# Building the layer input state on ScalarE, moving the start-up loads to its queue, and widening the early layer-2 partial products to chunk 1

A Trainium2 kernel in raw Bass, reviewed for correctness before it was run.

## The reference

~~~python
import numpy as np
import jax
import jax.numpy as jnp
def _softmax(x, axis=-1):
    return jax.nn.softmax(x, axis=axis)
def _gelu(x):
    return jax.nn.gelu(x, approximate=True)
def _silu(x):
    return jax.nn.silu(x)
def _sigmoid(x):
    return jax.nn.sigmoid(x)
def _layernorm(x, axis=-1, eps=1e-5):
    m = jnp.mean(x, axis=axis, keepdims=True)
    v = jnp.var(x, axis=axis, keepdims=True)
    return (x - m) / jnp.sqrt(v + eps)
def _scatter_add(tgt, idx, src, axis=0):
    return tgt.at[idx].add(src)
def _segment_sum(src, seg, n):
    return jax.ops.segment_sum(src, seg, n)
kernel_name = 'mk_adj_resnorm_d2_adj_64_ac3c1c'
def setup_inputs(seed: int = 0):
    np.random.seed(seed)
    _w = jnp.asarray
    def _rec_inputs():
        import jax
        import jax.numpy as jnp
        _gk = jax.random.key(seed)
        x = 0.0002141 + 1 * jax.random.normal(jax.random.fold_in(_gk, 1), (4096, 64), jnp.float32)
        _w = (1.0 + jnp.arange(4096, dtype=jnp.float32)) ** -0.5
        _w = _w / _w.mean()
        _pij = jnp.clip(0.000976562 * _w[:, None] * _w[None, :], 0.0, 1.0)
        _a = jax.random.uniform(jax.random.fold_in(_gk, 2), (4096, 4096)) < _pij
        _a = jnp.logical_or(_a, jnp.eye(4096, dtype=bool))
        _af = _a.astype(jnp.float32)
        _af = _af * jax.random.uniform(jax.random.fold_in(_gk, 3), (4096, 4096), jnp.float32, 0.05, 1)
        adj = _af
        return x, adj
    x, adj = _rec_inputs()
    def _L0_gnn_setup():
        import jax, jax.numpy as jnp
        import numpy as np
        N, D = (12288, 64)
        def _ggc(x, adj, W, wih, whh, bih, bhh):
            m = adj @ (x @ W)
            gi = m @ wih.T + bih
            gh = x @ whh.T + bhh
            i_r, i_z, i_n = jnp.split(gi, 3, axis=-1)
            h_r, h_z, h_n = jnp.split(gh, 3, axis=-1)
            r = jax.nn.sigmoid(i_r + h_r)
            z = jax.nn.sigmoid(i_z + h_z)
            n = jnp.tanh(i_n + r * h_n)
            return (1.0 - z) * n + z * x
        key = jax.random.key(seed)
        ks = jax.random.split(key, 8)
        s = 1.0 / np.sqrt(D)
        return {'x': jax.random.normal(ks[0], (N, D), jnp.float32), 'adj': jax.random.uniform(ks[1], (N, N), jnp.float32), 'W1': jax.random.normal(ks[2], (D, D), jnp.float32) * s, 'wih1': jax.random.normal(ks[3], (3 * D, D), jnp.float32) * s, 'whh1': jax.random.normal(ks[4], (3 * D, D), jnp.float32) * s, 'bih1': jnp.zeros((3 * D,), jnp.float32), 'bhh1': jnp.zeros((3 * D,), jnp.float32), 'W2': jax.random.normal(ks[5], (D, D), jnp.float32) * s, 'wih2': jax.random.normal(ks[6], (3 * D, D), jnp.float32) * s, 'whh2': jax.random.normal(ks[7], (3 * D, D), jnp.float32) * s, 'bih2': jnp.zeros((3 * D,), jnp.float32), 'bhh2': jnp.zeros((3 * D,), jnp.float32)}
    _L0_gnn_all = _L0_gnn_setup()
    _L0_gnn_in = {k: v for k, v in _L0_gnn_all.items() if k in ('W1', 'wih1', 'whh1', 'bih1', 'bhh1', 'W2', 'wih2', 'whh2', 'bih2', 'bhh2', )}
    del _L0_gnn_all
    def _L1_gnn_setup():
        import jax, jax.numpy as jnp
        import numpy as np
        N, D_IN, D_OUT = (8192, 64, 64)
        MAX_NEIGH = 100
        DECAY = 0.5
        key = jax.random.key(seed)
        k1, k2, k3, k4 = jax.random.split(key, 4)
        stdv = 1.0 / np.sqrt(D_OUT)
        inputs = {'input': jax.random.normal(k1, (N, D_IN), dtype=jnp.float32), 'adj': jax.random.randint(k2, (N, N), 0, 2).astype(jnp.float32), 'weight': jax.random.uniform(k3, (D_IN, D_OUT), minval=-stdv, maxval=stdv, dtype=jnp.float32), 'bias': jax.random.uniform(k4, (D_OUT,), minval=-stdv, maxval=stdv, dtype=jnp.float32)}
        return inputs
    _L1_gnn_all = _L1_gnn_setup()
    _L1_gnn_in = {k: v for k, v in _L1_gnn_all.items() if k in ('weight', 'bias', )}
    del _L1_gnn_all
    return {
        "x": x,
        "adj": adj,
        "L0_gnn_W1": _L0_gnn_in["W1"],
        "L0_gnn_wih1": _L0_gnn_in["wih1"],
        "L0_gnn_whh1": _L0_gnn_in["whh1"],
        "L0_gnn_bih1": _L0_gnn_in["bih1"],
        "L0_gnn_bhh1": _L0_gnn_in["bhh1"],
        "L0_gnn_W2": _L0_gnn_in["W2"],
        "L0_gnn_wih2": _L0_gnn_in["wih2"],
        "L0_gnn_whh2": _L0_gnn_in["whh2"],
        "L0_gnn_bih2": _L0_gnn_in["bih2"],
        "L0_gnn_bhh2": _L0_gnn_in["bhh2"],
        "L1_gnn_weight": _L1_gnn_in["weight"],
        "L1_gnn_bias": _L1_gnn_in["bias"],
    }
def reference(x, adj, L0_gnn_W1, L0_gnn_wih1, L0_gnn_whh1, L0_gnn_bih1, L0_gnn_bhh1, L0_gnn_W2, L0_gnn_wih2, L0_gnn_whh2, L0_gnn_bih2, L0_gnn_bhh2, L1_gnn_weight, L1_gnn_bias):
    import jax
    import jax.numpy as jnp
    def _L0_gnn_ref(x, adj, W1, wih1, whh1, bih1, bhh1, W2, wih2, whh2, bih2, bhh2):
        import jax, jax.numpy as jnp
        import numpy as np
        N, D = (12288, 64)
        def _ggc(x, adj, W, wih, whh, bih, bhh):
            m = adj @ (x @ W)
            gi = m @ wih.T + bih
            gh = x @ whh.T + bhh
            i_r, i_z, i_n = jnp.split(gi, 3, axis=-1)
            h_r, h_z, h_n = jnp.split(gh, 3, axis=-1)
            r = jax.nn.sigmoid(i_r + h_r)
            z = jax.nn.sigmoid(i_z + h_z)
            n = jnp.tanh(i_n + r * h_n)
            return (1.0 - z) * n + z * x
        h = jax.nn.relu(_ggc(x, adj, W1, wih1, whh1, bih1, bhh1))
        return jax.nn.relu(_ggc(h, adj, W2, wih2, whh2, bih2, bhh2))
    def _L1_gnn_ref(input, adj, weight, bias):
        import jax, jax.numpy as jnp
        import numpy as np
        N, D_IN, D_OUT = (8192, 64, 64)
        MAX_NEIGH = 100
        DECAY = 0.5
        support = input @ weight
        mask = (adj != 0).astype(support.dtype)
        rank = jnp.cumsum(mask, axis=1)
        deg = rank[:, -1:]
        k = jnp.minimum(deg, float(MAX_NEIGH))
        pos = rank - (deg - k)
        w = mask * jnp.where(pos > 0, DECAY ** (k - pos), 0.0)
        out = w @ support + bias
        return out
    x = _layernorm(x + _L0_gnn_ref(x, adj, L0_gnn_W1, L0_gnn_wih1, L0_gnn_whh1, L0_gnn_bih1, L0_gnn_bhh1, L0_gnn_W2, L0_gnn_wih2, L0_gnn_whh2, L0_gnn_bih2, L0_gnn_bhh2), axis=-1)
    x = _layernorm(x + _L1_gnn_ref(x, adj, L1_gnn_weight, L1_gnn_bias), axis=-1)
    return x
_drawn_inputs = setup_inputs
def setup_inputs(seed=0):
    import zlib
    import numpy as np
    out = dict(_drawn_inputs(seed))
    spreads = {'L0_gnn_bih1': (0.0, 0.391),
     'L0_gnn_bhh1': (0.0, 0.636),
     'L0_gnn_bih2': (0.0, 0.1),
     'L0_gnn_bhh2': (0.0, 0.377)}
    factors = {}
    for name, (base, spread) in spreads.items():
        noise = np.random.default_rng([zlib.crc32(name.encode()), seed]).standard_normal(out[name].shape)
        drawn = base * np.exp(spread * noise) if base else spread * noise
        out[name] = jnp.asarray(drawn.astype(out[name].dtype))
    for name, factor in factors.items():
        out[name] = (out[name] * factor).astype(out[name].dtype)
    return out
~~~

## The kernel before

This version passed the check below.

Parts that the change does not touch are left out, as marked.

~~~python
from contextlib import ExitStack
import concourse.bass as bass
from concourse import mybir
F32 = mybir.dt.float32
BF16 = mybir.dt.bfloat16
F16 = mybir.dt.float16
U8 = mybir.dt.uint8
U16 = mybir.dt.uint16
I8 = mybir.dt.int8
I32 = mybir.dt.int32
U32 = mybir.dt.uint32
ALU = mybir.AluOpType
ACT = mybir.ActivationFunctionType
AX_X = mybir.AxisListType.X
P = 128
N = 4096
D = 64
CW = 512
NCH = N // CW
KT = CW // P
NT = N // P
NP = NT // 2
PW = 2 * CW
SLOTS = 7
NEIGH = 100
GUARD = NT // 2
EDGE_BIT = 7
CODE_ZERO = (1 << EDGE_BIT) + GUARD
CODE_SHIFT = 27
EXP_ONE = 1 << 23
EPS = 1e-5
ROOT = 0.125
SET_POOL = 14
HW = CW // 2
BLK = KT * CW
TRI = (0, 0, 2, 3, 4, 4, 5, 5)
KEPT = range(2, 5)
M2_BANK = {2: 2, 3: 1, 4: 2, 5: 3, 6: 1, 7: 2}
M2_AFTER = {4: 2, 6: 3, 7: 4}
BY_TURNS = [0, 8, 1, 9, 2, 10, 3, 11, 4, 12, 5, 13, 6, 14, 7, 15]
PAIRS = [list(range(NP)), list(range(NP)),
         [0, 4, 1, 5, 8, 9, 10, 11, 6, 12, 7, 13, 2, 14, 3, 15],
         [0, 8, 1, 9, 2, 10, 3, 11, 6, 12, 7, 13, 4, 14, 5, 15],
         BY_TURNS, BY_TURNS] + [[0, 10, 1, 11, 2, 12, 3, 13, 4, 14, 5, 6, 7, 15, 8, 9]] * 2
QUADS = [(slice(0, 2), slice(2, 4), slice(4, 6), slice(6, 8))] * 2 + \
    [(slice(0, 4, 2), slice(4, 6), slice(1, 4, 2), slice(6, 8))] + \
    [(slice(0, 2), slice(4, 6), slice(2, 4), slice(6, 8))] * 3 + \
    [(slice(0, 2), slice(5, 7), slice(2, 4), slice(4, 8, 3))] * 2
NEED = [(8, 12, 16)] * 2 + [(8, 15, 16)] * 4 + [(8, 13, 16)] * 2
TURN = [(0, 10), (0, 11), (0, 12), (0, 13), (1, 10), (1, 11), (1, 12), (0, 14), (0, 15),
        (1, 13), (1, 14), (1, 15)]
LOADS = [(b, q) for b in range(NCH) for q in PAIRS[b]] + [(NCH + s, q) for s, q in TURN] + \
        [(NCH + s, q) for s in range(2, NCH) for q in range(2 * TRI[NCH - 1 - s], NP)]
LOAD_AT = {pair: n for n, pair in enumerate(LOADS)}
USED = [1 + max(n for n, (g, q) in enumerate(LOADS) if g == step) for step in range(2 * NCH)]
COMBINE = (0, 0, 0, 0, 0, 0, 0, 0)
GATES, SIG, TT, TANH, NEWH, RELU, NODE, TO_MID = 2, 2, 4, 5, 5, 6, 8, 9
FOLD, TO_BF, COUNT, START = 1, 3, 5, 6
KEEP, KEEP_ADD, GUARD_AT = 9, 10, 10
EARLY = NCH - 2
CHAIN_EARLY = {6: {10: 1, 11: 1, 12: 1, 14: 1}, 7: {5: 1, 8: 1, 10: 1, 12: 1}}
BY_SIGN = {6: (8, 9, 11, 13, 14), 7: (1, 8, 9, 11, 13, 14)}
N_EARLY = sum(sum(n.values()) for n in CHAIN_EARLY.values())
ALONG_PAIRS = {1: 11, 2: 12, 3: 12, 4: 12, 5: 12, 6: 11}
FIRST = [NCH * NP, *(NCH * NP + len(TURN) + sum(ALONG_PAIRS[u] for u in range(1, t))
                     for t in range(1, NCH))]
STATE_AT = [FIRST[1] - 1, *(n + SLOTS for n in FIRST[1:NCH - 1]), len(LOADS)]
RES_AT = [FIRST[1], *(n + SLOTS + 3 for n in FIRST[1:NCH - 1]), len(LOADS)]
ALONG = 4
ORDER = [(t - 2, i) for t in range(2, 7) for i in range(ALONG)] + \
    [(0, 4), (1, 4), (2, 4), (3, 4), (4, 4), (5, 0), (5, 1), (5, 2), (5, 3),
     (0, 5), (1, 5), (2, 5), (3, 5), (6, 0), (6, 1), (6, 2), (6, 3), (5, 4), (6, 4), (4, 5),
     (7, 0), (7, 1), (7, 2), (7, 3), (7, 4), (5, 5), (6, 5), (7, 5)] + \
    [(j, 6) for j in range(NCH)] + [(j, 7) for j in range(NCH)]
GATES_END, NODES_END = [(0, 4), (0, 5)], [(3, 4), (3, 5)]
AT = {block: n for n, block in enumerate(ORDER)}
RING = 5 * ALONG
NODE_AT = {1: 5, 2: 3, 3: 3, 4: 3, 5: 3, 6: 3}
SHARE_AT = {t: (0, 0, 3, 3) for t in range(2, 7)}
AHEAD = [(0, 4), (1, 4), (0, 5), (2, 4), (1, 5), (3, 4), (2, 5), (4, 4), (3, 5)]
REST = [block for block in ORDER[RING:] if block not in AHEAD]
PLACES = ["w0", "w1"] + [f"s{i}" for i in range(SLOTS)] + ["m"] + [f"d{i}" for i in range(1, 10)]
AGAIN = ["w0", "w1", "m"] + [f"d{i}" for i in range(1, 10)]
PLACE = {block: ("w0", "w1", "x" if n < 3 * ALONG else "k")[n % 3]
# ... lines 85 to 87 left out
BY_DVE = [REST[n] for n in (4, 6, 8, 10, 12, 14, 15, 17, 18, 20, 22, 24, 26, 28, 30, 32, 34)]
BY_ACT = [(0, 0), (0, 1), (0, 2), (0, 3), (1, 0), (1, 1), (1, 2), AHEAD[0]] + \
# ... lines 90 to 93 left out
ACT_EXPANDS = {1: (0, 0, 3), 2: (1, 1, 3), 3: (1, 1, 4), 4: (1, 1, 4), 5: (1, 1, 4),
               6: (1, 1, 3), 7: (1, 1, 2), 8: (1, 1, 3)}
DVE_EXPANDS = {1: (0, 0, 0), 2: (0, 0, 0), 3: (0, 0, 0), 4: (0, 0, 0), 5: (0, 0, 0), 6: (0, 0, 0),
               7: (0, 0, 3), 8: (2, 1, 4)}
ACT_END = (1, 1, 1, 1, 1, 1, 1, 0)
DVE_END = (1, 1, 1, 1, 1, 1, 1, 0)
# ... lines 100 to 105 left out
PLACE_USED = {f"s{i}": 1 + max(n for n in range(len(LOADS)) if n % SLOTS == i)
# ... lines 107 to 109 left out
AT_BI, AT_BH, AT_BNI, AT_BNH = AT_WT + D, AT_WT + D + 4, AT_WT + D + 8, AT_WT + D + 10
CONSTS = AT_BNH + 2
OUT_ACT = (0, 2, 4)
def signed(n):
    return n % NP in BY_SIGN.get(n // NP, ())
def masks_before(n):
    by_sign = sum(signed(m) for m in range(n))
    return n - by_sign, by_sign
def tile_step(j, k):
    return 4 * j + 3 - k + (j > 3)
def chain_tiles(first, last):
    return [(n // KT, KT - 1 - n % KT) for n in range(first, last)]
def codes_count(j, k, late=True):
    n = KT * j + KT - 1 - k
    return n + 1 + (N_EARLY if late else 0)
CHAIN = [chain_tiles(*x) for x in ((0, 4), (4, 10), (10, 14), (14, 18), (18, 22), (22, 27), (27, 32),
                                   (32, 32), (32, 32))]
def build(nc, adj_t, x_t, x_pairs, w1, consts, bias, out):
    with ExitStack() as ctx:
        def sb(name, shape, dt):
            return ctx.enter_context(nc.sbuf_tensor(name, shape, dt))
        def sem(name):
            return ctx.enter_context(nc.semaphore(name))
        codes = sb("codes", [P, NCH * NCH * BLK], U8)
        stream = sb("stream", [P, SLOTS, PW], F32)
        y, ysq, o_n = [stream[:, 2 * i:2 * i + 2, :].rearrange("p s (b k d) -> p (s b) k d",
                                                               k=KT, d=D) for i in range(3)]
        s_in = sb("s_in", [P, NT * D], F32)
        x1b = s_in
        s_mid = sb("s_mid", [P, NT * D], F32)
        hx = sb("hx", [P, N // 2], F32)
        wexp = sb("wexp", [P, 2, BLK], BF16)
        sums = wexp[:, 0, :].bitcast(U16)
# ... lines 143 to 182 left out
        m_acc = [ctx.enter_context(nc.psum_tensor(f"m_acc{i}", [P, CW], F32)) for i in range(2)]
        rz_ps, n_ps = [ctx.enter_context(nc.psum_tensor(name, [P, CW], F32))
# ... lines 185 to 187 left out
        out_ps = [ctx.enter_context(nc.psum_tensor(f"out{i}", [P, CW], F32)) for i in range(4)]
# ... lines 189 to 194 left out
        def kept_part(b):
            half = slice((b % 2) * D, (b % 2 + 1) * D)
            other = slice((1 - b % 2) * D, (2 - b % 2) * D)
            return half, other, (b - KEPT[0]) // 2
        def state_of(g):
            return hx[:, bass.ts(g if g < NCH else 2 * NCH - 1 - g, HW)]
        def block(j, i):
# ... lines 202 to 220 left out
        def support(j):
# ... lines 222 to 227 left out
            return at.rearrange("p (k h d) -> p k h d", h=2, d=D)
        def edges(c, b, first, n):
            at = (c * NCH + b) * BLK + first * CW
            return codes[:, at:at + n * CW]
        def quads(b, which):
            return codes[:, :].bitcast(U16).rearrange(
                "p (c b e) -> p c b e", c=NCH, b=NCH)[:, which, b, :]
        def tile_edges(c, k, dt):
            at = c * NCH * BLK
            return codes[:, at:at + NCH * BLK].bitcast(dt).rearrange(
                "p (b k i) -> p b k i", b=NCH, k=KT)[:, :, k, :]
        def running(n, dt):
            return run[n % 2][:, :].bitcast(dt).rearrange("p (b i) -> p b i", b=NCH)
        def halves(ps):
            return ps[:, :].rearrange("p (k h d) -> p k h d", h=2, d=D)
        def x1b_nodes(i):
            return x1b[:, i * KT * D:(i + 1) * KT * D].rearrange("p (k d) -> p k d", d=D)
        x_in = [sem(f"x_in{i}") for i in range(NCH)]
        w1_in, consts_loaded = sem("w1_in"), sem("consts_loaded")
        adj_in = [sem(f"adj_in{i}") for i in range(SLOTS)]
        pair_used, mask_made, sum_made = sem("pair_used"), sem("mask_made"), sem("sum_made")
        signs_read, squares_made = sem("signs_read"), sem("squares_made")
        s_bf_made, count_done, start_made = sem("s_bf_made"), sem("count_done"), sem("start_made")
        guarded, run_made, codes_made = sem("guarded"), sem("run_made"), sem("codes_made")
        xw_done, xw_copied = sem("xw_done"), sem("xw_copied")
        high_copied, m_ready = sem("high_copied"), sem("m_ready")
        m2_copied, m2_kept = sem("m2_copied"), sem("m2_kept")
        state_in, gates_done = sem("state_in"), sem("gates_done")
        rz_made = sem("rz_made")
        t_made, n_made, d_made, h_made = sem("t_made"), sem("n_made"), sem("d_made"), sem("h_made")
        node_done, s_mid_made = sem("node_done"), sem("s_mid_made")
        x_c_in, sq_made, sums_of_sq = sem("x_c_in"), sem("sq_made"), sem("sums_of_sq")
        var_made, rstd_made, x1_made = sem("var_made"), sem("rstd_made"), sem("x1_made")
        bias_centred, x1b_made = sem("bias_centred"), sem("x1b_made")
        sup_high, sup_made = sem("sup_high"), sem("sup_made")
        by_act, by_dve, block_done = sem("by_act"), sem("by_dve"), sem("block_done")
        half_made, y_made = sem("half_made"), sem("y_made")
        o_by_act, o_by_dve = sem("o_by_act"), sem("o_by_dve")
        out_stored = sem("out_stored")
        set_pool, set_dve, scale_made = sem("set_pool"), sem("set_dve"), sem("scale_made")
        w_max_made, bound_done = sem("w_max_made"), sem("bound_done")
        w_s_done, w_s_made, to_sup_done = sem("w_s_done"), sem("w_s_made"), sem("to_sup_done")
        to_sup_made = sem("to_sup_made")
        blk = ctx.enter_context(nc.Block())
        @blk.sync
        def _(sp):
            def load_x(c):
                at = slice(c * HW, (c + 1) * HW)
                sp.dma_start(hx[:, at], x_pairs[:, at]).then_inc(x_in[c], 16)
            def load(n):
                g, q = LOADS[n]
                if n >= SLOTS:
                    sp.wait_ge(pair_used, n - SLOTS + 1)
                    if n - SLOTS < NCH * NP:
                        by_dve, by_sign = masks_before(n - SLOTS + 1)
                        if signed(n - SLOTS):
                            sp.wait_ge(signs_read, by_sign)
                        else:
                            sp.wait_ge(mask_made, by_dve)
                sp.dma_start(stream[:, n % SLOTS, :], adj_t[g if g < NCH else 2 * NCH - 1 - g, q])\
                    .then_inc(adj_in[n % SLOTS], 16)
            def state1(g):
                if g > 0:
                    sp.wait_ge(gates_done, g)
                sp.dma_start(mx[D:P, :], x_t[:, bass.ts(g, CW)]).then_inc(state_in, 16)
            def state2(s):
                ch, g = NCH - 1 - s, NCH + s
                sp.wait_ge(gates_done, g)
                if s == 0:
                    sp.wait_ge(h_made, NCH)
                for e in range(2):
                    sp.dma_start(mx[D:P, e * HW:(e + 1) * HW],
                                 state_of(g)[e * D:(e + 1) * D, :]).then_inc(state_in, 16)
            def load_res(s):
                ch, g = NCH - 1 - s, NCH + s
                if s > 0:
                    sp.wait_ge(h_made, g)
                sp.dma_start(x_res[:, :], x_pairs[:, bass.ts(ch, HW)]).then_inc(x_c_in, 16)
            sp.dma_start(w_1[:, :], w1).then_inc(w1_in, 16)
            load_x(0)
            for b in range(NCH):
                for q in range(NP):
                    if q == NP - 1:
                        state1(b)
                    load(b * NP + q)
                    if b == 0 and q % 2 == 0 and q < NP - 2:
                        load_x(q // 2 + 1)
                    if b == 0 and q == 4:
                        sp.dma_start(const[:, :], consts).then_inc(consts_loaded, 16)
                        sp.dma_start(bias_b[:, :, :].rearrange("p k d -> p (k d)"), bias).then_inc(consts_loaded, 16)
            for n in range(NCH * NP, len(LOADS)):
                load(n)
                for s in range(NCH):
                    if n == STATE_AT[s]:
                        state2(s)
                    if n == RES_AT[s]:
                        load_res(s)
            state2(NCH - 1)
            load_res(NCH - 1)
            for i in range(NCH):
                if i in OUT_ACT:
                    sp.wait_ge(o_by_act, OUT_ACT.index(i) + 1)
                else:
                    sp.wait_ge(o_by_dve, i + 1 - sum(a < i for a in OUT_ACT))
                sp.dma_start(out[NCH - 1 - i], o_n[:, i]).then_inc(out_stored, 16)
            sp.wait_ge(out_stored, 16 * NCH)
        @blk.tensor
        def _(pe):
            def x_w1(c):
                pe.wait_ge(x_in[c], 16)
                if c == 0:
                    pe.wait_ge(w1_in, 16)
                if c >= 2:
                    pe.wait_ge(xw_copied, c - 1)
                for k in range(2):
                    last = nc.tensor.matmul((rz_ps, n_ps)[c % 2][:, k * P:(k + 1) * P],
                                            hx[:, (c * 2 + k) * P:(c * 2 + k + 1) * P],
                                            w_1[:, :], start=True, stop=True)
                last.then_inc(xw_done, 1)
            def pair(n, q, state, to, start, stop):
                for u in range(2):
                    t = 2 * q + u
                    last = nc.tensor.matmul(to[D * u:D * (u + 1), :], state[:, t * D:(t + 1) * D],
                                            stream[:, n % SLOTS, u * CW:(u + 1) * CW],
                                            start=start[u], stop=stop)
                return last
            def product1(b, q):
                n = LOAD_AT[b, q]
                pe.wait_ge(adj_in[n % SLOTS], 16 * (n // SLOTS + 1))
                last = pair(n, q, s_in, m_acc[b % 2], [q == PAIRS[b][0]] * 2, q == PAIRS[b][-1])
                twice = [p for p in PAIRS[b] if p < 2 * TRI[b]]
                if q in twice:
                    first = q == twice[0]
                    pe.wait_ge(s_mid_made, q // 2 + 1)
                    if first:
                        if b == 5:
                            pe.wait_ge(to_sup_made, 4)
                        if b in M2_AFTER:
                            pe.wait_ge(m2_kept, KEPT.index(M2_AFTER[b]) + 1)
                    last = pair(n, q, s_mid, m2_bank(b), [first] * 2, q == twice[-1] and b in KEPT)
                last.then_inc(pair_used, 1)
            def product2(s, q):
                g, ch = NCH + s, NCH - 1 - s
# ... lines 371 to 373 left out
                if first:
                    pe.wait_ge(m_ready, {3: NCH, 4: NCH - 1}.get(s, s + 7))
                    if ch in KEPT:
                        half, _, at = kept_part(ch)
                        pe.wait_ge(m2_kept, len(KEPT))
                        nc.tensor.matmul(acc_bank(g)[half, :], ident2[half, :], kept[half, at, :],
                                         start=True, stop=False)
                pe.wait_ge(adj_in[n % SLOTS], 16 * (n // SLOTS + 1))
                starts = [first and not (ch in KEPT and ch % 2 == u) for u in range(2)]
                pair(n, q, s_mid, acc_bank(g), starts, n == USED[g] - 1).then_inc(pair_used, 1)
            def count(b):
                pe.wait_ge(s_bf_made, b + 1)
                if b >= 1:
                    pe.wait_ge(start_made, b)
                nc.tensor.matmul(count_ps[:, :], tri[:, :], s_bf[:, :],
                                 start=True, stop=True).then_inc(count_done, 1)
            def gates(g):
                layer = g // NCH
                pe.wait_ge(m_ready, g + 1)
                pe.wait_ge(state_in, 16 * (g + 1) if g < NCH else 16 * NCH + 32 * (g - NCH + 1))
                if g > 0:
                    pe.wait_ge(h_made, g)
                    if layer == 0 or g == NCH:
                        pe.wait_ge(s_mid_made, g)
                    else:
                        pe.wait_ge(x1_made, g - NCH)
                for part, to in enumerate((rz_ps, n_ps)):
                    for e in range(2):
                        nc.tensor.matmul(to[e * D:(e + 1) * D, 0:HW],
                                         w_rz[layer][:, part * D:(part + 1) * D],
                                         mx[:, e * HW:(e + 1) * HW], start=True, stop=True)
                for e in range(2):
                    for part, to in enumerate((rz_ps, n_ps)):
                        rows = slice((1 - part) * D, (2 - part) * D)
                        last = nc.tensor.matmul(to[e * D:(e + 1) * D, HW:CW],
                                                w_n[layer][rows, part * D:(part + 1) * D],
                                                mx[rows, e * HW:(e + 1) * HW],
                                                start=True, stop=True)
                last.then_inc(gates_done, 1)
            def node(g):
                layer = g // NCH
                pe.wait_ge(h_made, g + 1)
                if layer:
                    pe.wait_ge(to_sup_made, 4)
# ... lines 418 to 485 left out
            for n, (s, q) in enumerate(TURN):
# ... lines 487 to 491 left out
                if n == 5:
                    node(NCH - 1)
            def chunk2(t, first):
                gates(NCH + t - 1)
                for n in range(ALONG_PAIRS[t] + 1):
# ... lines 497 to 513 left out
        def _(act):
            def high(g):
                act.wait_ge(pair_used, USED[g])
                if g > 0:
                    act.wait_ge(m_ready, g)
                if g - 1 in KEPT:
                    act.wait_ge(m2_kept, KEPT.index(g - 1) + 1)
                nc.scalar.activation(m_high[0:D, :], acc_bank(g)[D:P, :], ACT.Copy)\
                    .then_inc(high_copied, 1)
            def keep_copy(b):
                half, other, _ = kept_part(b)
                act.wait_ge(pair_used, USED[b])
                act.wait_ge(m_ready, b + 1)
                nc.scalar.activation(m_high[half, :], m2_bank(b)[other, :], ACT.Copy)\
                    .then_inc(m2_copied, 1)
            def sign_mask(b, q):
                n, p = b * NP + q, PAIRS[b][q]
                to = edges(p // 2, b, 2 * (p % 2), 2)
                act.wait_ge(adj_in[n % SLOTS], 16 * (n // SLOTS + 1))
                nc.scalar.activation(to.bitcast(I8), stream[:, n % SLOTS, :], ACT.Sign)\
                    .then_inc(signs_read, 1)
                act.wait_ge(signs_read, masks_before(n)[1] + 1)
                nc.scalar.activation(to, to.bitcast(I8), ACT.Square).then_inc(squares_made, 1)
            def to_bf(b):
                act.wait_ge(sum_made, 6 * (b + 1))
                if b > 0:
                    act.wait_ge(count_done, b)
                nc.scalar.activation(s_bf[:, :], sums[:, 0:CW // 2].bitcast(U8), ACT.Copy)\
                    .then_inc(s_bf_made, 1)
            def sigmoids(g):
                layer = g // NCH
                for part in range(2):
                    act.wait_ge(gates_done, g + 1)
                    if g > 0:
                        act.wait_ge(d_made, 3 * g)
                    nc.scalar.activation(rz[:, bass.ts(part, HW)], (r_ps, z_ps)[part], ACT.Sigmoid,
                                         bias=b_rz[:, 2 * layer + part:2 * layer + part + 1])\
                        .then_inc(rz_made, 1)
            def tanh(g):
                layer = g // NCH
                act.wait_ge(t_made, 2 * (g + 1))
                nc.scalar.activation(n_g[:, :], t_n[:, :], ACT.Tanh,
                                     bias=b_ni[:, layer:layer + 1]).then_inc(n_made, 1)
            def relu(g):
                act.wait_ge(d_made, 3 * (g + 1))
                nc.scalar.activation(state_of(g), t_n[:, :], ACT.Relu).then_inc(h_made, 1)
            def to_s_mid(c):
                act.wait_ge(node_done, c + 1)
                nc.scalar.activation(s_mid[:, bass.ts(c, KT * D)], node_ps[:, 0:KT * D], ACT.Copy)\
                    .then_inc(s_mid_made, 1)
            def start_run(b):
                act.wait_ge(count_done, b + 1)
                nc.scalar.activation(run[0][:, bass.ts(b, CW)], count_ps[:, :], ACT.Relu,
                                     bias=start_bias[:, :]).then_inc(start_made, 1)
            def square(s):
                act.wait_ge(node_done, NCH + s + 1)
                if s > 0:
                    act.wait_ge(sums_of_sq, s)
                nc.scalar.activation(sq[:, :, :], halves(node_ps)[:, :, 0, :], ACT.Square,
                                     scale=ROOT).then_inc(sq_made, 1)
            def split_high(s):
                act.wait_ge(x1_made, s + 1)
                if s == 2:
                    act.wait_ge(block_done, AT[0, 3] + 1)
                if s == 6:
                    act.wait_ge(pair_used, len(LOADS))
                nc.scalar.activation(support(s)[:, :, 0, :], sup_f, ACT.Copy).then_inc(sup_high, 1)
            def expand(j, i):
                act.wait_ge(codes_made, codes_count(j, 0))
                if place_free((j, i)):
                    act.wait_ge(block_done, place_free((j, i)))
                if PLACE[j, i] in PLACE_USED:
                    act.wait_ge(pair_used, PLACE_USED[PLACE[j, i]])
                nc.scalar.activation(weights(j, i).bitcast(U16), block(j, i), ACT.Relu,
                                     bias=code_bias[:, :], scale=float(P)).then_inc(by_act, 1)
            act.wait_ge(set_pool, SET_POOL)
            act.wait_ge(set_dve, 3)
            for b in range(1, NCH):
                for q in range(NP):
                    if q == 0:
                        high(b - 1)
                    if q == SIG:
                        sigmoids(b - 1)
                    if q == TO_BF:
                        to_bf(b - 1)
                    if q == TANH:
                        tanh(b - 1)
                    if q == RELU:
                        relu(b - 1)
                    if q == START:
                        start_run(b - 1)
                    if q == TO_MID:
                        to_s_mid(b - 1)
                    if q == KEEP and b - 1 in KEPT:
                        keep_copy(b - 1)
                    if signed(b * NP + q):
                        sign_mask(b, q)
            high(NCH - 1)
            to_bf(NCH - 1)
            sigmoids(NCH - 1)
            tanh(NCH - 1)
            relu(NCH - 1)
            start_run(NCH - 1)
            to_s_mid(NCH - 1)
            high(NCH)
            made = 0
            def expand_next(n):
                nonlocal made
                for _ in range(n):
                    expand(*BY_ACT[made])
                    made += 1
            for t in range(1, NCH + 1):
                g = NCH + t - 1
                before_square, before_split, after = ACT_EXPANDS[t]
                sigmoids(g)
                tanh(g)
                if t < NCH:
                    high(g + 1)
                expand_next(before_square)
                square(t - 1)
                expand_next(before_split)
                split_high(t - 1)
                expand_next(after)
            for i in range(NCH):
                act.wait_ge(y_made, i + 1)
                nc.scalar.activation(ysq[:, i], y[:, i], ACT.Square, scale=ROOT)\
                    .then_inc(sq_made, 1)
                expand_next(ACT_END[i])
                if i - 2 in OUT_ACT:
                    b = i - 2
                    act.wait_ge(rstd_made, NCH + b + 1)
                    for k in range(KT):
                        last = nc.scalar.activation(o_n[:, b, k, :], y[:, b, k, :],
# ... lines 647 to 678 left out
        def _(dve):
            def xw_copy(c):
                dve.wait_ge(xw_done, c + 1)
                at = s_in[:, c * KT * D:(c + 1) * KT * D]
                nc.vector.tensor_copy(
                    at.rearrange("p (h k d) -> p k h d", h=2, k=2),
                    (rz_ps, n_ps)[c % 2][:, 0:KT * D].rearrange("p (k h d) -> p k h d", h=2, k=2))\
                    .then_inc(xw_copied, 1)
            def weight_max():
                dve.wait_ge(consts_loaded, 16 * 2)
                nc.vector.tensor_reduce(w_max[0:D, 0:1], w_t[0:D, :], AX_X, ALU.max,
                                        apply_absolute_value=True).then_inc(w_max_made, 1)
            def constants():
                dve.wait_ge(bound_done, 1)
                nc.vector.tensor_scalar(w_max[:, 1:2], spare_ps[:, 0:1], 2.0 ** -100, None,
                                        ALU.max).then_inc(set_dve, 1)
# ... lines 695 to 706 left out
                dve.wait_ge(set_dve, 5)
                nc.vector.tensor_scalar(centre_s[:, :], centre[:, :], w_max[:, 3:4], 2.0 ** 7,
                                        ALU.mult, ALU.mult).then_inc(scale_made, 1)
                nc.vector.tensor_scalar(unscale[:, :], w_max[:, 2:3], 2.0 ** (CODE_SHIFT - 7),
                                        None, ALU.mult).then_inc(set_dve, 1)
            def centre_bias():
                nc.vector.tensor_reduce(stat[:, 0, :], bias_b[:, :, :], AX_X, ALU.add)\
                    .then_inc(bias_centred, 1)
                dve.wait_ge(bias_centred, 1)
                nc.vector.tensor_scalar(stat[:, 1, :], stat[:, 0, :], -1.0 / D, None, ALU.mult)\
                    .then_inc(bias_centred, 1)
                dve.wait_ge(bias_centred, 2)
                nc.vector.tensor_tensor(bias_b[:, :, :], bias_b[:, :, :],
                                        stat[:, 1, :].unsqueeze(2).to_broadcast([P, KT, D]),
                                        ALU.add).then_inc(bias_centred, 1)
            def mask(b, q):
                n, p = b * NP + q, PAIRS[b][q]
                dve.wait_ge(adj_in[n % SLOTS], 16 * (n // SLOTS + 1))
                nc.vector.tensor_scalar(edges(p // 2, b, 2 * (p % 2), 2), stream[:, n % SLOTS, :],
                                        0.0, None, ALU.not_equal).then_inc(mask_made, 1)
            def sum_quads(b, part):
# ... lines 728 to 745 left out
            def guard(late):
                dve.wait_ge(start_made, NCH if late else EARLY)
                at = run[0][:, EARLY * CW:] if late else run[0][:, 0:EARLY * CW]
                nc.vector.tensor_scalar(at.bitcast(U16), at.bitcast(U16), float(GUARD * 257),
                                        None, ALU.add).then_inc(guarded, 1)
            def chain(j, k, late=True):
# ... lines 752 to 754 left out
                if n == 0:
                    dve.wait_ge(guarded, 2 if late else 1)
                if i > 1:
                    dve.wait_ge(run_made, i - 1 + (j > 3))
# ... lines 759 to 772 left out
            def keep_add(b):
                half, _, at = kept_part(b)
                dve.wait_ge(m2_copied, KEPT.index(b) + 1)
                nc.vector.tensor_tensor(kept[half, at, :], m2_bank(b)[half, :], m_high[half, :],
                                        ALU.add).then_inc(m2_kept, 1)
            def combine(g):
                dve.wait_ge(pair_used, USED[g])
                dve.wait_ge(high_copied, g + 1)
                if g > 0:
                    dve.wait_ge(gates_done, g)
                nc.vector.tensor_tensor(mx[0:D, :], acc_bank(g)[0:D, :], m_high[0:D, :], ALU.add)\
                    .then_inc(m_ready, 1)
            def n_input(g):
                layer = g // NCH
                dve.wait_ge(rz_made, 2 * g + 1)
                dve.wait_ge(gates_done, g + 1)
                if g > 0:
                    dve.wait_ge(h_made, g)
                nc.vector.scalar_tensor_tensor(t_n[:, :], nh_ps, b_nh[:, layer:layer + 1],
                                               r_g, ALU.add, ALU.mult).then_inc(t_made, 1)
# ... lines 793 to 796 left out
            def new_h(g):
                dve.wait_ge(rz_made, 2 * g + 2)
                dve.wait_ge(t_made, 2 * g + 2)
                nc.vector.tensor_tensor(zh, state_of(g), z_g, ALU.mult).then_inc(d_made, 1)
                dve.wait_ge(n_made, g + 1)
                nc.vector.scalar_tensor_tensor(t_n[:, :], z_g, -1.0, n_g[:, :], ALU.add, ALU.mult)\
# ... lines 803 to 805 left out
            def residual(g):
# ... lines 807 to 809 left out
                nc.vector.scalar_tensor_tensor(h_c[:, :], t_n[:, :], 0.0, x_res[:, :],
                                               ALU.max, ALU.add).then_inc(h_made, 1)
            early = 0
            xw_copy(0)
            for b in range(NCH):
                for q in range(NP):
                    if b > 0 and q == COMBINE[b]:
                        combine(b - 1)
                    if not signed(b * NP + q):
                        mask(b, q)
                    if b == 0 and q % 2 == 1 and q < NP - 1:
                        xw_copy(q // 2 + 1)
                    if q + 1 in NEED[b]:
                        sum_quads(b, NEED[b].index(q + 1))
                    if b == 0 and q == 9:
                        weight_max()
                    if b == 0 and q == 13:
                        constants()
                        centre_bias()
                    if b > 0:
                        if q == FOLD:
                            fold_sums(b - 1)
                        if q == TT:
                            n_input(b - 1)
                        if q == NEWH:
                            new_h(b - 1)
                        if q == KEEP_ADD and b - 1 in KEPT:
                            keep_add(b - 1)
                    if b == EARLY and q == GUARD_AT:
                        guard(False)
                    if b in CHAIN_EARLY and q in CHAIN_EARLY[b]:
                        for _ in range(CHAIN_EARLY[b][q]):
                            chain(*chain_tiles(early, early + 1)[0], False)
# ... lines 843 to 882 left out
            def expand(j, i):
# ... lines 884 to 886 left out
                if PLACE[j, i] in PLACE_USED:
                    dve.wait_ge(pair_used, PLACE_USED[PLACE[j, i]])
                nc.vector.tensor_scalar(weights(j, i).bitcast(U16), block(j, i), float(P),
                                        -float(P * CODE_ZERO), ALU.mult, ALU.add)\
# ... lines 891 to 951 left out
def kernel(x, adj, L0_gnn_W1, L0_gnn_wih1, L0_gnn_whh1, L0_gnn_bih1, L0_gnn_bhh1, L0_gnn_W2,
# ... lines 953 to 961 left out
    for i, (wih, whh, bi, bh) in enumerate((
# ... lines 963 to 969 left out
        for e in range(2):
            rows = slice(e * D, (e + 1) * D)
            for part in range(2):
                consts[rows, AT_BI + 2 * i + part] = bi[part * D:(part + 1) * D]
                consts[rows, AT_BH + 2 * i + part] = bh[part * D:(part + 1) * D]
            consts[rows, AT_BNI + i], consts[rows, AT_BNH + i] = bi[P:3 * D], bh[P:3 * D]
    for e in range(2):
        consts[e * D:(e + 1) * D, AT_W2 + e * D:AT_W2 + (e + 1) * D] = L0_gnn_W2
    consts[0:D, AT_WT:AT_WT + D] = np.asarray(L1_gnn_weight).T
    w1 = np.zeros((P, P), np.float32)
    w1[0:D, 0:D] = w1[D:P, D:P] = L0_gnn_W1
    arrays = {
        "adj_t": adj_t,
        "x_t": np.ascontiguousarray(nodes),
        "x_pairs": np.ascontiguousarray(
            nodes.reshape(D, NCH, 2, 2 * P).transpose(2, 0, 1, 3)).reshape(P, N // 2),
        "w1": w1,
        "consts": consts,
        "bias": np.tile(np.asarray(L1_gnn_bias), (P, KT)),
    }
    nc = bacc.Bacc("TRN2", target_bir_lowering=False, num_devices=1, dynamic_dma_scratch_size=1024)
    aps = {name: nc.dram_tensor(f"in_{name}", a.shape, mybir.dt.from_np(a.dtype),
                                kind="ExternalInput").ap() for name, a in arrays.items()}
    out = nc.dram_tensor("out_nodes", (N, D), F32, kind="ExternalOutput").ap()
    build(nc, out=out.rearrange("(p c k) d -> c p k d", k=KT, p=P), **aps)
    r = run_bass_kernel_spmd(nc, [{f"in_{name}": a for name, a in arrays.items()}], core_ids=[0])
    return r.results[0]["out_nodes"]
~~~

## The change

The change takes the per-chunk state loads off the Sync queue. ScalarE now copies each chunk of `hx` into the lower half of `mx`, so `x_t` and the layer-2 state DMAs disappear. The start-up loads are grouped and issued from ScalarE, the bias load moves to the end of chunk 4's loads, and its centring moves to chunk 5. Chunk 1 also computes its part of layer 2 during the first pass and parks it in `kept`, which removes two adjacency loads from the second pass.

~~~diff
--- before.py
+++ after.py
@@ -32,40 +32,43 @@
 ROOT = 0.125
 SET_POOL = 14
 HW = CW // 2
 BLK = KT * CW
-TRI = (0, 0, 2, 3, 4, 4, 5, 5)
-KEPT = range(2, 5)
-M2_BANK = {2: 2, 3: 1, 4: 2, 5: 3, 6: 1, 7: 2}
-M2_AFTER = {4: 2, 6: 3, 7: 4}
+TRI = (0, 1, 2, 3, 4, 4, 5, 5)
+KEPT = range(1, 5)
+M2_BANK = {1: 1, 2: 2, 3: 1, 4: 2, 5: 3, 6: 1, 7: 2}
+M2_AFTER = {3: 1, 4: 2, 6: 3, 7: 4}
 BY_TURNS = [0, 8, 1, 9, 2, 10, 3, 11, 4, 12, 5, 13, 6, 14, 7, 15]
-PAIRS = [list(range(NP)), list(range(NP)),
+PAIRS = [list(range(NP)), [2, 4, 3, 5, 8, 9, 10, 11, 6, 12, 7, 13, 0, 14, 1, 15],
          [0, 4, 1, 5, 8, 9, 10, 11, 6, 12, 7, 13, 2, 14, 3, 15],
          [0, 8, 1, 9, 2, 10, 3, 11, 6, 12, 7, 13, 4, 14, 5, 15],
          BY_TURNS, BY_TURNS] + [[0, 10, 1, 11, 2, 12, 3, 13, 4, 14, 5, 6, 7, 15, 8, 9]] * 2
-QUADS = [(slice(0, 2), slice(2, 4), slice(4, 6), slice(6, 8))] * 2 + \
+QUADS = [(slice(0, 2), slice(2, 4), slice(4, 6), slice(6, 8)),
+         (slice(1, 3), slice(4, 6), slice(0, 4, 3), slice(6, 8))] + \
     [(slice(0, 4, 2), slice(4, 6), slice(1, 4, 2), slice(6, 8))] + \
     [(slice(0, 2), slice(4, 6), slice(2, 4), slice(6, 8))] * 3 + \
     [(slice(0, 2), slice(5, 7), slice(2, 4), slice(4, 8, 3))] * 2
-NEED = [(8, 12, 16)] * 2 + [(8, 15, 16)] * 4 + [(8, 13, 16)] * 2
+NEED = [(8, 12, 16)] + [(8, 15, 16)] * 5 + [(8, 13, 16)] * 2
 TURN = [(0, 10), (0, 11), (0, 12), (0, 13), (1, 10), (1, 11), (1, 12), (0, 14), (0, 15),
         (1, 13), (1, 14), (1, 15)]
 LOADS = [(b, q) for b in range(NCH) for q in PAIRS[b]] + [(NCH + s, q) for s, q in TURN] + \
         [(NCH + s, q) for s in range(2, NCH) for q in range(2 * TRI[NCH - 1 - s], NP)]
 LOAD_AT = {pair: n for n, pair in enumerate(LOADS)}
 USED = [1 + max(n for n, (g, q) in enumerate(LOADS) if g == step) for step in range(2 * NCH)]
+X_IN = ((0, 1), (1, 2), (2, 4), (4, 8))
+X_PART = [n for n, (first, end) in enumerate(X_IN) for _ in range(first, end)]
+BIAS_AT = 5
 COMBINE = (0, 0, 0, 0, 0, 0, 0, 0)
 GATES, SIG, TT, TANH, NEWH, RELU, NODE, TO_MID = 2, 2, 4, 5, 5, 6, 8, 9
 FOLD, TO_BF, COUNT, START = 1, 3, 5, 6
 KEEP, KEEP_ADD, GUARD_AT = 9, 10, 10
 EARLY = NCH - 2
 CHAIN_EARLY = {6: {10: 1, 11: 1, 12: 1, 14: 1}, 7: {5: 1, 8: 1, 10: 1, 12: 1}}
 BY_SIGN = {6: (8, 9, 11, 13, 14), 7: (1, 8, 9, 11, 13, 14)}
 N_EARLY = sum(sum(n.values()) for n in CHAIN_EARLY.values())
-ALONG_PAIRS = {1: 11, 2: 12, 3: 12, 4: 12, 5: 12, 6: 11}
+ALONG_PAIRS = {1: 11, 2: 12, 3: 12, 4: 11, 5: 11, 6: 11}
 FIRST = [NCH * NP, *(NCH * NP + len(TURN) + sum(ALONG_PAIRS[u] for u in range(1, t))
                      for t in range(1, NCH))]
-STATE_AT = [FIRST[1] - 1, *(n + SLOTS for n in FIRST[1:NCH - 1]), len(LOADS)]
 RES_AT = [FIRST[1], *(n + SLOTS + 3 for n in FIRST[1:NCH - 1]), len(LOADS)]
 ALONG = 4
 ORDER = [(t - 2, i) for t in range(2, 7) for i in range(ALONG)] + \
     [(0, 4), (1, 4), (2, 4), (3, 4), (4, 4), (5, 0), (5, 1), (5, 2), (5, 3),
@@ -123,9 +126,9 @@
     n = KT * j + KT - 1 - k
     return n + 1 + (N_EARLY if late else 0)
 CHAIN = [chain_tiles(*x) for x in ((0, 4), (4, 10), (10, 14), (14, 18), (18, 22), (22, 27), (27, 32),
                                    (32, 32), (32, 32))]
-def build(nc, adj_t, x_t, x_pairs, w1, consts, bias, out):
+def build(nc, adj_t, x_pairs, w1, consts, bias, out):
     with ExitStack() as ctx:
         def sb(name, shape, dt):
             return ctx.enter_context(nc.sbuf_tensor(name, shape, dt))
         def sem(name):
@@ -241,19 +244,19 @@
         def halves(ps):
             return ps[:, :].rearrange("p (k h d) -> p k h d", h=2, d=D)
         def x1b_nodes(i):
             return x1b[:, i * KT * D:(i + 1) * KT * D].rearrange("p (k d) -> p k d", d=D)
-        x_in = [sem(f"x_in{i}") for i in range(NCH)]
-        w1_in, consts_loaded = sem("w1_in"), sem("consts_loaded")
+        x_in = [sem(f"x_in{i}") for i in range(len(X_IN))]
+        w1_in, consts_loaded, bias_in = sem("w1_in"), sem("consts_loaded"), sem("bias_in")
         adj_in = [sem(f"adj_in{i}") for i in range(SLOTS)]
         pair_used, mask_made, sum_made = sem("pair_used"), sem("mask_made"), sem("sum_made")
         signs_read, squares_made = sem("signs_read"), sem("squares_made")
         s_bf_made, count_done, start_made = sem("s_bf_made"), sem("count_done"), sem("start_made")
         guarded, run_made, codes_made = sem("guarded"), sem("run_made"), sem("codes_made")
         xw_done, xw_copied = sem("xw_done"), sem("xw_copied")
         high_copied, m_ready = sem("high_copied"), sem("m_ready")
         m2_copied, m2_kept = sem("m2_copied"), sem("m2_kept")
-        state_in, gates_done = sem("state_in"), sem("gates_done")
+        state_made, gates_done = sem("state_made"), sem("gates_done")
         rz_made = sem("rz_made")
         t_made, n_made, d_made, h_made = sem("t_made"), sem("n_made"), sem("d_made"), sem("h_made")
         node_done, s_mid_made = sem("node_done"), sem("s_mid_made")
         x_c_in, sq_made, sums_of_sq = sem("x_c_in"), sem("sq_made"), sem("sums_of_sq")
@@ -270,11 +273,8 @@
         to_sup_made = sem("to_sup_made")
         blk = ctx.enter_context(nc.Block())
         @blk.sync
         def _(sp):
-            def load_x(c):
-                at = slice(c * HW, (c + 1) * HW)
-                sp.dma_start(hx[:, at], x_pairs[:, at]).then_inc(x_in[c], 16)
             def load(n):
                 g, q = LOADS[n]
                 if n >= SLOTS:
                     sp.wait_ge(pair_used, n - SLOTS + 1)
@@ -285,45 +285,24 @@
                         else:
                             sp.wait_ge(mask_made, by_dve)
                 sp.dma_start(stream[:, n % SLOTS, :], adj_t[g if g < NCH else 2 * NCH - 1 - g, q])\
                     .then_inc(adj_in[n % SLOTS], 16)
-            def state1(g):
-                if g > 0:
-                    sp.wait_ge(gates_done, g)
-                sp.dma_start(mx[D:P, :], x_t[:, bass.ts(g, CW)]).then_inc(state_in, 16)
-            def state2(s):
-                ch, g = NCH - 1 - s, NCH + s
-                sp.wait_ge(gates_done, g)
-                if s == 0:
-                    sp.wait_ge(h_made, NCH)
-                for e in range(2):
-                    sp.dma_start(mx[D:P, e * HW:(e + 1) * HW],
-                                 state_of(g)[e * D:(e + 1) * D, :]).then_inc(state_in, 16)
             def load_res(s):
                 ch, g = NCH - 1 - s, NCH + s
                 if s > 0:
                     sp.wait_ge(h_made, g)
                 sp.dma_start(x_res[:, :], x_pairs[:, bass.ts(ch, HW)]).then_inc(x_c_in, 16)
-            sp.dma_start(w_1[:, :], w1).then_inc(w1_in, 16)
-            load_x(0)
             for b in range(NCH):
                 for q in range(NP):
-                    if q == NP - 1:
-                        state1(b)
                     load(b * NP + q)
-                    if b == 0 and q % 2 == 0 and q < NP - 2:
-                        load_x(q // 2 + 1)
-                    if b == 0 and q == 4:
-                        sp.dma_start(const[:, :], consts).then_inc(consts_loaded, 16)
-                        sp.dma_start(bias_b[:, :, :].rearrange("p k d -> p (k d)"), bias).then_inc(consts_loaded, 16)
+                    if b == BIAS_AT - 1 and q == NP - 1:
+                        sp.dma_start(bias_b[:, :, :].rearrange("p k d -> p (k d)"), bias)\
+                            .then_inc(bias_in, 16)
             for n in range(NCH * NP, len(LOADS)):
                 load(n)
                 for s in range(NCH):
-                    if n == STATE_AT[s]:
-                        state2(s)
                     if n == RES_AT[s]:
                         load_res(s)
-            state2(NCH - 1)
             load_res(NCH - 1)
             for i in range(NCH):
                 if i in OUT_ACT:
                     sp.wait_ge(o_by_act, OUT_ACT.index(i) + 1)
@@ -333,9 +312,9 @@
             sp.wait_ge(out_stored, 16 * NCH)
         @blk.tensor
         def _(pe):
             def x_w1(c):
-                pe.wait_ge(x_in[c], 16)
+                pe.wait_ge(x_in[X_PART[c]], 16)
                 if c == 0:
                     pe.wait_ge(w1_in, 16)
                 if c >= 2:
                     pe.wait_ge(xw_copied, c - 1)
@@ -389,9 +368,9 @@
                                  start=True, stop=True).then_inc(count_done, 1)
             def gates(g):
                 layer = g // NCH
                 pe.wait_ge(m_ready, g + 1)
-                pe.wait_ge(state_in, 16 * (g + 1) if g < NCH else 16 * NCH + 32 * (g - NCH + 1))
+                pe.wait_ge(state_made, 2 * (g + 1))
                 if g > 0:
                     pe.wait_ge(h_made, g)
                     if layer == 0 or g == NCH:
                         pe.wait_ge(s_mid_made, g)
@@ -556,8 +535,19 @@
                                      bias=b_ni[:, layer:layer + 1]).then_inc(n_made, 1)
             def relu(g):
                 act.wait_ge(d_made, 3 * (g + 1))
                 nc.scalar.activation(state_of(g), t_n[:, :], ACT.Relu).then_inc(h_made, 1)
+            def state(g):
+                if g < NCH:
+                    act.wait_ge(x_in[X_PART[g]], 16)
+                else:
+                    act.wait_ge(h_made, NCH)
+                if g > 0:
+                    act.wait_ge(gates_done, g)
+                for e in range(2):
+                    nc.scalar.activation(mx[D:P, e * HW:(e + 1) * HW],
+                                         state_of(g)[e * D:(e + 1) * D, :], ACT.Copy)\
+                        .then_inc(state_made, 1)
             def to_s_mid(c):
                 act.wait_ge(node_done, c + 1)
                 nc.scalar.activation(s_mid[:, bass.ts(c, KT * D)], node_ps[:, 0:KT * D], ACT.Copy)\
                     .then_inc(s_mid_made, 1)
@@ -585,9 +575,21 @@
                 if PLACE[j, i] in PLACE_USED:
                     act.wait_ge(pair_used, PLACE_USED[PLACE[j, i]])
                 nc.scalar.activation(weights(j, i).bitcast(U16), block(j, i), ACT.Relu,
                                      bias=code_bias[:, :], scale=float(P)).then_inc(by_act, 1)
+            def load_x(n):
+                at = slice(X_IN[n][0] * HW, X_IN[n][1] * HW)
+                act.dma_start(hx[:, at], x_pairs[:, at]).then_inc(x_in[n], 16)
+            load_x(0)
+            act.dma_start(w_1[:, :], w1).then_inc(w1_in, 16)
+            load_x(1)
+            load_x(2)
+            act.wait_ge(xw_done, 1)
+            load_x(3)
+            act.wait_ge(pair_used, 2)
+            act.dma_start(const[:, :], consts).then_inc(consts_loaded, 16)
             act.wait_ge(set_pool, SET_POOL)
+            state(0)
             act.wait_ge(set_dve, 3)
             for b in range(1, NCH):
                 for q in range(NP):
                     if q == 0:
@@ -597,8 +599,9 @@
                     if q == TO_BF:
                         to_bf(b - 1)
                     if q == TANH:
                         tanh(b - 1)
+                        state(b)
                     if q == RELU:
                         relu(b - 1)
                     if q == START:
                         start_run(b - 1)
@@ -614,8 +617,9 @@
             tanh(NCH - 1)
             relu(NCH - 1)
             start_run(NCH - 1)
             to_s_mid(NCH - 1)
+            state(NCH)
             high(NCH)
             made = 0
             def expand_next(n):
                 nonlocal made
@@ -628,8 +632,9 @@
                 sigmoids(g)
                 tanh(g)
                 if t < NCH:
                     high(g + 1)
+                    state(g + 1)
                 expand_next(before_square)
                 square(t - 1)
                 expand_next(before_split)
                 split_high(t - 1)
@@ -684,9 +689,9 @@
                     at.rearrange("p (h k d) -> p k h d", h=2, k=2),
                     (rz_ps, n_ps)[c % 2][:, 0:KT * D].rearrange("p (k h d) -> p k h d", h=2, k=2))\
                     .then_inc(xw_copied, 1)
             def weight_max():
-                dve.wait_ge(consts_loaded, 16 * 2)
+                dve.wait_ge(consts_loaded, 16)
                 nc.vector.tensor_reduce(w_max[0:D, 0:1], w_t[0:D, :], AX_X, ALU.max,
                                         apply_absolute_value=True).then_inc(w_max_made, 1)
             def constants():
                 dve.wait_ge(bound_done, 1)
@@ -709,8 +714,9 @@
                                         ALU.mult, ALU.mult).then_inc(scale_made, 1)
                 nc.vector.tensor_scalar(unscale[:, :], w_max[:, 2:3], 2.0 ** (CODE_SHIFT - 7),
                                         None, ALU.mult).then_inc(set_dve, 1)
             def centre_bias():
+                dve.wait_ge(bias_in, 16)
                 nc.vector.tensor_reduce(stat[:, 0, :], bias_b[:, :, :], AX_X, ALU.add)\
                     .then_inc(bias_centred, 1)
                 dve.wait_ge(bias_centred, 1)
                 nc.vector.tensor_scalar(stat[:, 1, :], stat[:, 0, :], -1.0 / D, None, ALU.mult)\
@@ -824,8 +830,9 @@
                     if b == 0 and q == 9:
                         weight_max()
                     if b == 0 and q == 13:
                         constants()
+                    if b == BIAS_AT and q == 13:
                         centre_bias()
                     if b > 0:
                         if q == FOLD:
                             fold_sums(b - 1)
@@ -979,9 +986,8 @@
     w1 = np.zeros((P, P), np.float32)
     w1[0:D, 0:D] = w1[D:P, D:P] = L0_gnn_W1
     arrays = {
         "adj_t": adj_t,
-        "x_t": np.ascontiguousarray(nodes),
         "x_pairs": np.ascontiguousarray(
             nodes.reshape(D, NCH, 2, 2 * P).transpose(2, 0, 1, 3)).reshape(P, N // 2),
         "w1": w1,
         "consts": consts,
~~~

## The check

The check is the build for the chip, then a run in the instruction-level simulator with its race detector on. The run must end, and the outputs must be finite and agree with the reference within bounds. The ways it can end:

A. it passes
B. a data race: two accesses to the same memory (SBUF, PSUM or DRAM) that nothing orders, a PSUM bank conflict among them
C. a semaphore race: a wait that different increments can meet, or an increment or clear that is not ordered with a wait and can change what the wait sees
D. deadlock or hang: instructions wait on each other for ever, whether the build finds the cycle, the simulator stops, or the run times out
E. NaN or inf turns up in an output or on the way
F. wrong values: finite, but they differ from the reference by more than the check allows
G. a read of memory that was never written or still holds another tile's data, or an access out of bounds
H. the build refuses the kernel: no space, an operand or instruction that the hardware rules do not allow, or a check of the builder such as low-precision accumulation
I. the chip stops the program with an error

## The review, before the run

**State copies.** `hx[e*D+d, g*HW+j]` is node `g*CW+e*HW+j`, so the two copies fill `mx[D:P]` exactly as `x_t` did. Each `state(g)` adds 2 to `state_made`, and `gates(g)` waits for `2 * (g + 1)`. States 0, 1..7, 8 and 9..15 are all issued, giving 32 increments.
- The overwrite of `mx` is held by `act.wait_ge(gates_done, g)`.
- `relu(g)` overwrites the chunk only after `gates(g)`, which already waited for `state(g)`.
- For layer 2, `h_made >= NCH` covers ScalarE's own earlier writes. Later increments cannot falsify it.
- There is no cycle: `state(b)` runs after `tanh(b-1)`, which already needed `gates(b-1)`.

**Start-up loads.** `X_PART` is [0,0+1,2,2,3,3,3,3], and each `x_in` semaphore has one DMA of 16. The constants load waits for `pair_used` 2, which needs neither the constants nor any later ScalarE work. `consts_loaded` now reaches 16, and the visible wait was lowered to match. The bias has its own semaphore, issued at b=4 and waited for at b=5. `load_res(0)` loses the order that `state2(0)` gave it, which matters only if `x_res` shares memory.

**Chunk 1 order.** `PAIRS[1]` is a permutation of 0..15.
- After eight pairs, groups 1, 2, 4 and 5 are complete. After fifteen, groups 0 and 3 are, and group 6 is too. This matches `QUADS[1]` and `(8, 15, 16)`.
- Pairs 0 and 1 sit at positions 12 and 14, after `node(0)` at 8 and `to_s_mid(0)` at 9.

**PSUM and kept slots.** Bank 1 is written at b=1 and again at b=3 behind `m2_kept >= 1`. Bank 2 at b=4 waits for 2; b=6 and b=7 wait for 3 and 4. `kept_part` gives chunks 1..4 four distinct half-slots: (upper,0), (lower,0), (upper,1), (lower,1). `high(2)` now waits for `keep_add(1)`.

**Load counts.** There are 128+12+68=208 loads, and `ALONG_PAIRS` sums to 68. `FIRST[1:]` is 140, 151, 163, 175, 186, 197, 208. `RES_AT[6]` is 207, still a real index. Every `USED[g]` falls before its gates.

**Least trusted: when `kept` becomes free.** `PLACE` uses `"x" if n < 3 * ALONG else "k"`. A 4 KiB `"k"` place matches `kept`, whose two 512-column fp32 slots are exactly one `BLK` of bf16. Its first user is ring block n=14, (3,2).

By the counts in `ACT_EXPANDS`, ScalarE expands (3,2) at t=4, after `split_high(3)`. Previously the last read of `kept` was the identity matmul that opens s=5, at load 166. That lies in `chunk2(3)`, before `gates(11)`, so `sigmoids(11)` waiting for `gates_done` 12 ordered the overwrite for free.

Now chunk 1 (s=6) also seeds from `kept`, at load 178. That is offset 3 inside `chunk2(4)`, after `gates(11)`, and it waits for `m_ready` 13. The implicit order is therefore gone.

The other waits ScalarE has passed by then are `node_done` 12, `x1_made` 4 and, for (3,1), `block_done` 11 from block (2,2). Node and shared blocks sit at n=3. If they precede product 3 in the loop, as `range(ALONG_PAIRS[t] + 1)` suggests, none of them covers the seed matmul. `place_free` finds no earlier user of `"k"`. The only remaining guard is an entry for `"k"` in `PLACE_USED`; the visible line fills only the stream slots, and the change adds nothing. In time the matmul probably runs first, so values would survive, but nothing visible orders the read before the write.

**Numerics.** The Copy is fp32 to fp32. The chunk-1 sum only changes its order of addition.

Chances: A 0.39, B 0.46, C 0.02, D 0.04, E 0.01, F 0.03, G 0.02, H 0.02, I 0.01.
Forecast: B

## The result

The version failed with a data race.

~~~text
RaceCondition: Single-core race (core 0)
WRITE(kept) without proper synchronization with prior op READ(kept) which is PE instruction #796, but this WRITE is only synchronized with PE instructions through #779.
Prior Instruction I-1847 :  PE Matmult wait:S[m2_kept]>=4 out=[dt.float32@m_acc0_set+32768:[[512, 64], [1, 512]]] in=[dt.float32@kept_set+65536:[[1024, 64], [1, 512]], dt.float32@ident2_set+4096:[[64, 64], [1, 64]]] start_tensor_calc=True stop_tensor_calc=False tile_size=(64, 64) tile_position=(64, 64) 
Current Instruction I-3375 : ACT Activation wait:S[pair_used]>=167 out=[dt.uint16@kept_set:[[2048, 128], [1, 2048]]] in=[dt.uint8@codes_set+75776:[[131072, 128], [1, 2048]], dt.float32@code_bias_set:[[1, 128], [1, 1]], 128, 0] func=ActivationFunctionType.Relu  update:S[by_act]++1
  Fi
~~~

## The repair

A later version passed the same check. Against the failing version:

~~~diff
--- before.py
+++ after.py
@@ -78,19 +78,19 @@
 GATES_END, NODES_END = [(0, 4), (0, 5)], [(3, 4), (3, 5)]
 AT = {block: n for n, block in enumerate(ORDER)}
 RING = 5 * ALONG
 NODE_AT = {1: 5, 2: 3, 3: 3, 4: 3, 5: 3, 6: 3}
 SHARE_AT = {t: (0, 0, 3, 3) for t in range(2, 7)}
 AHEAD = [(0, 4), (1, 4), (0, 5), (2, 4), (1, 5), (3, 4), (2, 5), (4, 4), (3, 5)]
 REST = [block for block in ORDER[RING:] if block not in AHEAD]
 PLACES = ["w0", "w1"] + [f"s{i}" for i in range(SLOTS)] + ["m"] + [f"d{i}" for i in range(1, 10)]
 AGAIN = ["w0", "w1", "m"] + [f"d{i}" for i in range(1, 10)]
-PLACE = {block: ("w0", "w1", "x" if n < 3 * ALONG else "k")[n % 3]
+PLACE = {block: ("w0", "w1", "x" if n < 4 * ALONG else "k")[n % 3]
          for n, block in enumerate(ORDER[:RING])}
 PLACE.update({block: f"d{n}" for n, block in zip((1, 3, 2, 5, 4, 7, 6, 9, 8), AHEAD)})
 PLACE.update({block: (PLACES + AGAIN + AGAIN)[n] for n, block in enumerate(REST)})
 BY_DVE = [REST[n] for n in (4, 6, 8, 10, 12, 14, 15, 17, 18, 20, 22, 24, 26, 28, 30, 32, 34)]
 BY_ACT = [(0, 0), (0, 1), (0, 2), (0, 3), (1, 0), (1, 1), (1, 2), AHEAD[0]] + \
     [block for j in range(1, 4) for block in
      [(j, 3), (j + 1, 0), (j + 1, 1), AHEAD[2 * j - 1], (j + 1, 2), AHEAD[2 * j]]] + \
     [(4, 3), REST[0], REST[1], AHEAD[7], AHEAD[8]] + \
     [block for block in REST[2:] if block not in BY_DVE]
@@ -102,19 +102,19 @@
 DVE_END = (1, 1, 1, 1, 1, 1, 1, 0)
 def place_free(block):
     place = PLACE[block]
     before = [n for n in range(AT[block]) if PLACE[ORDER[n]] == place]
     if place[0] == "d":
         before.append(AT[int(place[1:]) // 2, 1 if int(place[1:]) % 2 else 3])
     return max(before) + 1 if before else 0
 PLACE_USED = {f"s{i}": 1 + max(n for n in range(len(LOADS)) if n % SLOTS == i)
               for i in range(SLOTS)}
-PLACE_USED.update({"m": len(LOADS), "x": NCH * NP, "k": USED[2 * NCH - 4] + 1})
+PLACE_USED.update({"m": len(LOADS), "x": NCH * NP, "k": USED[2 * NCH - 3] + 1})
 AT_RZ, AT_N, AT_W2, AT_WT = 0, 2 * P, 4 * P, 5 * P
 AT_BI, AT_BH, AT_BNI, AT_BNH = AT_WT + D, AT_WT + D + 4, AT_WT + D + 8, AT_WT + D + 10
 CONSTS = AT_BNH + 2
 OUT_ACT = (0, 2, 4)
 def signed(n):
     return n % NP in BY_SIGN.get(n // NP, ())
 def masks_before(n):
     by_sign = sum(signed(m) for m in range(n))
     return n - by_sign, by_sign
~~~

## Which parts matter

Each of these was run through the same check:

- only the part of the repair at lines 87 to 87 (from `PLACE = {block: ("w0", "w1", "x" if n < 3 * ALONG else "k")[n % 3]`) of the failing version: passed the check
- only the part of the repair at lines 111 to 111 (from `PLACE_USED.update({"m": len(LOADS), "x": NCH * NP, "k": USED[2 * NCH -`) of the failing version: passed the check

## Why

The fault comes from `KEPT = range(1, 5)` together with a guard that the change did not touch. The guard is `PLACE_USED.update({"m": len(LOADS), "x": NCH * NP, "k": USED[2 * NCH - 4] + 1})`, which the printed failing version leaves out but the repair diff shows. The place named `"k"` is the `kept` buffer, reused for expanded weights. The `"k"` entry says how many pairs the PE must have used before ScalarE may write there.

**Before the change.** The kept chunks were 2, 3 and 4, which layer 2 handles at s = 5, 4 and 3. The last reader of `kept` was the identity matmul opening s = 5.
- The loads before s = 5 number 128 + 12 + 8 + 8 + 10 = 166, so that matmul belongs to load 166.
- `USED[2 * NCH - 4]` is `USED[12]`, the end of s = 4, which is 166.
- The wait of 167 therefore covered the last reader exactly.

**After the change.** Chunk 1 is kept too and is handled at s = 6. Step s = 5 has 12 loads, so the seed matmul of s = 6 belongs to load 178 and is certain only when `pair_used` reaches 179. The wait stayed at 167.

**The message.** The PE read is `kept_set+65536` with a row of 1024 elements, which is partition 64, slot 0. That is what `kept_part(1)` returns. Its wait `S[m2_kept]>=4` is `len(KEPT)`. The ScalarE write covers all of `kept_set` and waits for `S[pair_used]>=167`, the stale number.

Only ring entries n = 14 and n = 17 have place `"k"`: blocks (3,2) and (4,1). In `BY_ACT` (3,2) has index 18 and is expanded at t = 4, after `split_high(3)`. Block (4,1) has index 22 and is expanded at t = 5. The codes offset 75776 is 37 × 2048, that is c = 4, b = 5. That fits (3,2) if `block` counts down from 7, but its lines are left out.

**Why no other wait helps (3,2).** `sigmoids(11)` waits for `gates(11)`, which opens `chunk2(4)` at load 175. The seed is at load 178, later in the same chunk. `square(3)` waits for `node_done` 12. Since the checker still finds no order, `node(11)` must come before the seed in the PE stream. What PE #779 is was not counted out.

**The repair.** Each of its two lines passed alone.
- `"k": USED[2 * NCH - 3] + 1` raises the wait to 178 + 1 = 179, after the last seed matmul. This is a real ordering and restores the guard's meaning. It creates no deadlock, since that part alone passed.
- `n < 4 * ALONG` moves n = 14 to place `"x"`, so (3,2) no longer writes `kept`. Only (4,1) still does. With the old wait of 167 it is ordered by program order: at t = 5 ScalarE has passed `sigmoids(12)`, which needs `gates(12)` at the head of `chunk2(5)`, after load 185. This is a real cure too, but the order is implicit.

Neither line merely silences the check. Together they are redundant for the race. Why both were kept is not settled; with only the higher wait, (3,2) may wait longer, and no timing is shown.

The ScalarE state copies, the regrouped start-up loads and the moved bias load are not touched by the repair, and the message names none of them.

## On a chip

It could do harm. The architecture overview of the Trainium skill says that engines run in parallel and that unsynchronised access to the same memory is a real hazard, so an early ScalarE write would replace chunk 1's kept partial sum with weight bits and spoil the values built on it; nothing shown says that the chip would report this. Whether the timing on a chip would ever let the write win is not shown.

## The review in hindsight

The review named the cause and the letter. The deciding step was to recompute the last reader of `kept`: "Now chunk 1 (s=6) also seeds from `kept`, at load 178. That is offset 3 inside `chunk2(4)`, after `gates(11)`". It then listed other waits ScalarE had passed before expanding (3,2) and, on a condition about `chunk2`, found none that covers that matmul. The list was not complete: `high(12)`, issued earlier at t = 4, waits for `pair_used` 166, which does not cover load 178 either. The tool message agrees on the buffer, the partitions and the chunk.

It also said that the only remaining guard would be an entry for `"k"` in `PLACE_USED` that the change does not update. That entry existed in a line left out above, and it was stale. The remark that `gates_done` 12 had ordered the old version "for free" was right, but that was not the only order: the wait of 167 ordered it as well.

Its condition about `chunk2`, that node and shared blocks come before product 3, is supported for `node(11)` by the failure itself.

The review writes `X_PART` as "[0,0+1,2,2,3,3,3,3]"; with 0+1 read as 1 these are the code's values, [0,1,2,2,3,3,3,3].

## What to carry to other kernels

When a change widens the set of items parked in a buffer, recompute the last reader of that buffer and compare it with every guard that lets the buffer be reused. A guard written as a fixed index, such as `USED[2 * NCH - 4] + 1`, does not follow a change to `KEPT`. Put numbers on both sides: here the wait was 167 and the last read was certain only at 179. An order that held through another wait can also vanish when the last read moves into a later chunk of the loop.
